# A change to a kernel

A Trainium2 kernel in Tile. Each change is traced through the code before it is run; then its result is given, and at the end why.

## The inputs

From the reference program:

~~~python
kernel_name = 'mk_perceiver_d1_seqx_r2_65d88d'
~~~

The reference program's inputs, by name, type and shape:

~~~text
x: float32 [1, 512, 512]
ctx_1024: float32 [1, 8192, 512]
L0_xattn_Wq: float32 [512, 1024]
L0_xattn_bq: float32 [1024]
L0_xattn_Wk: float32 [512, 1024]
L0_xattn_bk: float32 [1024]
L0_xattn_Wv: float32 [512, 1024]
L0_xattn_bv: float32 [1024]
L0_xattn_Wo: float32 [1024, 512]
L0_xattn_bo: float32 [512]
L0_attn_norm1_w: float32 [512]
L0_attn_norm2_w: float32 [512]
L0_attn_in_proj_w: float32 [2048, 512]
L0_attn_conv_w: float32 [1024, 1, 4]
L0_attn_conv_b: float32 [1024]
L0_attn_x_proj_w: float32 [64, 1024]
L0_attn_dt_proj_w: float32 [1024, 32]
L0_attn_dt_proj_b: float32 [1024]
L0_attn_A_log: float32 [1024, 16]
L0_attn_D: float32 [1024]
L0_attn_out_proj_w: float32 [512, 1024]
L0_attn_w1: float32 [2048, 512]
L0_attn_w3: float32 [2048, 512]
L0_attn_w2: float32 [512, 2048]
L0_ffn_router_w: float32 [16, 512]
L0_ffn_gate_up_w: float32 [16, 512, 1024]
L0_ffn_down_w: float32 [16, 512, 512]
L0_ffn_shared_gate_w: float32 [1024, 512]
L0_ffn_shared_up_w: float32 [1024, 512]
L0_ffn_shared_down_w: float32 [512, 1024]
~~~

## The kernel

This version passes the check below. Parts that the changes do not touch are left out, as marked.

~~~python
from contextlib import ExitStack
import concourse.bass as bass
import concourse.tile as tile
from concourse import mybir
from concourse.masks import make_identity
from concourse._compat import with_exitstack
F16 = mybir.dt.float16
F32 = mybir.dt.float32
AF = mybir.ActivationFunctionType
ALU = mybir.AluOpType
AX = mybir.AxisListType
PSUM = bass.MemoryType.PSUM
DRAM = bass.MemoryType.DRAM
P = 128
NQ = 512
DM = 512
NC4 = DM // P
NPAIR = 8
CH = 512
NCH = 8192 // CH
NT = CH // P
WS = 16.0
WF = 64.0
PSHIFT = 6.93
@with_exitstack
def perceiver_layer(ctx: ExitStack, tc: tile.TileContext, a: dict, out: bass.AP):
    nc = tc.nc
    const = ctx.enter_context(tc.tile_pool(name="const", bufs=1))
    scr = ctx.enter_context(tc.tile_pool(name="scr", bufs=1, space=DRAM))
    ident = const.tile([P, P], F32, name="ident")
    make_identity(nc, ident)
    x_sb = const.tile([P, 4, DM], F32, name="x_sb")
    nc.sync.dma_start(x_sb, a["x"])
    oT = const.tile([P, 2, NPAIR, NQ], F16, name="oT", tag="big16")
    oTh, oTl = oT[:, 0], oT[:, 1]
    ctx_d = [scr.tile([P, 2, NC4, CH], F16, name=f"ctx_d{c}") for c in range(NCH)]
    v_d = [
# ... lines 38 to 58 stand in the diff
        for i in range(4):
            nc.vector.bn_stats(st[:, i, :], src[:, i, :])
            nc.vector.bn_aggr(mv[:, i, :], st[:, i, :])
        return mv
    def layernorm(pool, dst, src, tag, eps=1e-5):
        mv = norm_stats(pool, src, tag)
        rs = pool.tile([P, 4], F32, name=f"rs_{tag}", tag="rs")
        nc.vector.tensor_scalar(rs, mv[:, :, 1], eps, None, ALU.add)
        nc.scalar.activation(rs, rs, AF.Sqrt)
        nc.vector.reciprocal(rs, rs)
        for i in range(4):
            nc.vector.tensor_scalar(
                dst[:, i, :], src[:, i, :], mv[:, i, 0:1], rs[:, i : i + 1], ALU.subtract, ALU.mult
            )
    def rmsnorm(pool, dst, src, tag, eps=1e-6):
        mv = norm_stats(pool, src, tag)
        ms = pool.tile([P, 4], F32, name=f"ms_{tag}", tag="ms")
        nc.vector.tensor_mul(ms, mv[:, :, 0], mv[:, :, 0])
        nc.vector.tensor_add(ms, ms, mv[:, :, 1])
        nc.vector.tensor_scalar(ms, ms, eps, None, ALU.add)
        nc.scalar.activation(ms, ms, AF.Sqrt)
        nc.vector.reciprocal(ms, ms)
        for i in range(4):
            nc.vector.tensor_scalar(dst[:, i, :], src[:, i, :], ms[:, i : i + 1], None, ALU.mult)
    def transpose_split(psp, tag, src, hi, lo, scale=None, full=None):
        for d in range(NC4):
            pt = psp.tile([P, NQ], F32, name=f"pt_{tag}", tag=tag)
            for i in range(4):
                nc.tensor.transpose(pt[:, i * P : (i + 1) * P], src[:, i, d * P : (d + 1) * P], ident)
            if scale is None:
                nc.scalar.copy(hi[:, d, :], pt)
                nc.vector.tensor_tensor(lo[:, d, :], pt, hi[:, d, :], ALU.subtract)
                if full is not None:
                    nc.scalar.copy(full[:, d, :], pt)
            else:
                sc = scale[:, d : d + 1]
                nc.scalar.activation(hi[:, d, :], pt, AF.Copy, scale=sc)
                nc.vector.scalar_tensor_tensor(lo[:, d, :], pt, sc, hi[:, d, :], ALU.mult, ALU.subtract)
    def split_dve(hi, lo, src):
        nc.vector.tensor_copy(hi, src)
        nc.vector.tensor_tensor(lo, src, hi, ALU.subtract)
    attn = ExitStack()
# ... lines 101 to 114 stand in the diff
        b = sb1.tile([P, 2, CH], F16, name=f"kb{i}")
        nc.gpsimd.memset(b[64:128], 0.0)
# ... lines 117 to 123 stand in the diff
    bq_sb = sb1.tile([P, NPAIR], F32, name="bq_sb")
    bk_sb = sb1.tile([P, NPAIR], F32, name="bk_sb")
    bv_sb = sb1.tile([P, NPAIR], F32, name="bv_sb")
    nc.sync.dma_start(bq_sb, a["bq"])
    nc.sync.dma_start(bk_sb, a["bk"])
    nc.sync.dma_start(bv_sb, a["bv"])
    nc.vector.tensor_scalar(bk_sb, bk_sb, WS, None, ALU.mult)
    def load_w(src, n, tag):
        st = sb2.tile([P, NC4, n], F32, name=f"wst_{tag}", tag="wst", bufs=1)
        nc.sync.dma_start(st, src)
        hi = sb2.tile([P, NC4, n], F16, name=f"wh_{tag}", tag=f"wh{tag}")
        lo = sb2.tile([P, NC4, n], F16, name=f"wl_{tag}", tag=f"wl{tag}")
        nc.scalar.activation(hi, st, AF.Copy, scale=WS)
        nc.vector.scalar_tensor_tensor(lo, st, WS, hi, ALU.mult, ALU.subtract)
        return hi, lo
    xTh = sb1.tile([P, NC4, NQ], F16, name="xTh")
    xTl = sb1.tile([P, NC4, NQ], F16, name="xTl")
    xn = sb2.tile([P, 4, DM], F32, name="xn", tag="runm", bufs=1)
    layernorm(sb1, xn, x_sb, "ln0")
    transpose_split(ps_j, "pj", xn, xTh, xTl)
    def mm3(ps, wh, wl, xh, xl, n, start=True, stop=True):
        for i in range(n):
            nc.tensor.matmul(ps, lhsT=wh(i), rhs=xh(i), start=start and i == 0, stop=False)
            nc.tensor.matmul(ps, lhsT=wh(i), rhs=xl(i), start=False, stop=False)
            nc.tensor.matmul(ps, lhsT=wl(i), rhs=xh(i), start=False, stop=stop and i == n - 1)
    def qproj(p):
        wh, wl = load_w(a["Wq"][p], P, "q")
        ps = ps_j.tile([P, NQ], F32, name=f"psq{p}", tag="pj")
        mm3(ps, lambda i: wh[:, i, :], lambda i: wl[:, i, :], lambda i: xTh[:, i, :], lambda i: xTl[:, i, :], NC4)
        q32 = sb2.tile([P, NQ], F32, name="q32", tag="t2k", bufs=2)
# ... lines 154 to 161 stand in the diff
            nc.sync.dma_start(qhh[64:128, hh, :], hl[s, 0, :])
            nc.sync.dma_start(qlm[0:64, hh, :], hl[s, 1, :])
        return qhh, qlm
# ... lines 165 to 171 stand in the diff
        nc.sync.dma_start(ctx_d[c], t)
        return t
    def ctx_load(c):
# ... lines 175 to 184 stand in the diff
        nc.vector.scalar_tensor_tensor(hl[:, 1, :], ps, bk, hl[:, 0, :], ALU.add, ALU.subtract)
        k = kpool.tile([P, 2, CH], F16, name="k")
        for hh in range(2):
# ... lines 188 to 226 stand in the diff
        nc.scalar.activation(r, pt[0:8, :], AF.Copy, bias=PSHIFT, scale=-1.0)
        for hh in range(2):
# ... lines 229 to 348 stand in the diff
    t1 = es.enter_context(tc.tile_pool(name="t1", bufs=1))
    wp = es.enter_context(tc.tile_pool(name="wp", bufs=3))
# ... lines 351 to 358 stand in the diff
    def accum(accs, xh, xl, w, n0, n, total):
        for j in range(n):
            k = n0 + j
            wh, wl = w[:, 0, j * 512 : j * 512 + 512], w[:, 1, j * 512 : j * 512 + 512]
            for i in range(4):
                sl = slice(i * P, (i + 1) * P)
                nc.tensor.matmul(accs[i], lhsT=xh(k)[:, sl], rhs=wh, start=k == 0, stop=False)
                nc.tensor.matmul(accs[i], lhsT=xh(k)[:, sl], rhs=wl, start=False, stop=False)
                nc.tensor.matmul(accs[i], lhsT=xl(k)[:, sl], rhs=wh, start=False, stop=k == total - 1)
    def block(ps, w, j, xh, xl):
        wr = w.rearrange("p x (b d m) -> p x b d m", b=2, d=NC4)
        mm3(ps, lambda i: wr[:, 0, j, i, :], lambda i: wr[:, 1, j, i, :], lambda i: xh[:, i, :], lambda i: xl[:, i, :], NC4)
    u_sb = t1.tile([P, 4, DM], F32, name="u_sb")
    hTh = t1.tile([P, NC4, NQ], F16, name="hTh")
    hTl = t1.tile([P, NC4, NQ], F16, name="hTl")
    h_sb = t1.tile([P, 4, DM], F32, name="h_sb")
    nw1 = t1.tile([P, NC4], F32, name="nw1")
    nw2 = t1.tile([P, NC4], F32, name="nw2")
    nc.sync.dma_start(nw1, a["nw1"])
    nc.sync.dma_start(nw2, a["nw2"])
    bo_bc = t1.tile([P, DM], F32, name="bo_bc")
    nc.sync.dma_start(bo_bc, a["bo"].to_broadcast((P, DM)))
    po = acc4("po")
    for i in range(4):
        w = piece("Wo", i)
        accum(po, lambda k: oTh[:, k, :], lambda k: oTl[:, k, :], w, 2 * i, 2, NPAIR)
    for i in range(4):
        nc.vector.scalar_tensor_tensor(x_sb[:, i, :], po[i], IW, x_sb[:, i, :], ALU.mult, ALU.add)
        nc.vector.tensor_add(x_sb[:, i, :], x_sb[:, i, :], bo_bc)
    layernorm(t1, u_sb, x_sb, "ln1")
    rmsnorm(t1, h_sb, u_sb, "rm1")
    transpose_split(psr, "pr", h_sb, hTh, hTl, scale=nw1)
    with tc.tile_pool(name="m1", bufs=1) as m1, tc.tile_pool(name="m2", bufs=2) as m2:
        cw = m1.tile([P, 8, 4], F32, name="cw")
        cb = m1.tile([P, 8], F32, name="cb")
        dtb = m1.tile([P, 8], F32, name="dtb")
        Dv = m1.tile([P, 8], F32, name="Dv")
        Av = m1.tile([P, 8, 16], F32, name="Av")
        for t, n in ((cw, "cw"), (cb, "cb"), (dtb, "dtb"), (Dv, "D"), (Av, "A")):
            nc.sync.dma_start(t, a[n])
        nc.scalar.activation(Av, Av, AF.Exp)
        nc.vector.tensor_scalar(Av, Av, -1.0, None, ALU.mult)
        xpf = m1.tile([P, 8, 64], F32, name="xpf")
        nc.sync.dma_start(xpf, a["xp"])
        xph = m1.tile([P, 8, 64], F16, name="xph")
        xpl = m1.tile([P, 8, 64], F16, name="xpl")
        nc.scalar.activation(xph, xpf, AF.Copy, scale=WF)
        nc.vector.scalar_tensor_tensor(xpl, xpf, WF, xph, ALU.mult, ALU.subtract)
        dtf = m1.tile([32, 1024], F32, name="dtf")
        nc.sync.dma_start(dtf, a["dtw"])
        dtw = m1.tile([P, 1024], F16, name="dtw")
        dtx = m1.tile([P, NQ], F16, name="dtx")
        nc.gpsimd.memset(dtw, 0.0)
        nc.gpsimd.memset(dtx, 0.0)
        nc.scalar.activation(dtw[0:32], dtf, AF.Copy, scale=WF)
        nc.vector.scalar_tensor_tensor(dtw[64:96], dtf, WF, dtw[0:32], ALU.mult, ALU.subtract)
        nc.scalar.copy(dtw[32:64], dtw[0:32])
        xin = const.tile([P, 8, NQ], F32, name="xin", tag="big16")
        yTh = m1.tile([P, 8, NQ], F16, name="yTh")
        yTl = m1.tile([P, 8, NQ], F16, name="yTl")
        for i in range(4):
            w = piece("inp", i)
            for j in range(2):
# ... lines 422 to 431 stand in the diff
                nc.scalar.activation(xin[:, eb, :], xc, AF.Silu, bias=cb[:, eb : eb + 1])
                split_dve(yTh[:, eb, :], yTl[:, eb, :], xin[:, eb, :])
        psd = psr.tile([64, NQ], F32, name="psd", tag="pr")
        mm3(psd, lambda i: xph[:, i, :], lambda i: xpl[:, i, :], lambda i: yTh[:, i, :], lambda i: yTl[:, i, :], 8)
        xd = m1.tile([64, NQ], F32, name="xd")
        nc.scalar.activation(xd, psd, AF.Copy, scale=IW)
        bc_d = scr.tile([32, NQ], F32, name="bc_d")
        nc.sync.dma_start(bc_d, xd[32:64])
        Bb = m1.tile([P, 16, NQ], F32, name="Bb")
        Cb = m1.tile([P, 16, NQ], F32, name="Cb")
        bc_f = bc_d.rearrange("(o n) t -> o (n t)", o=1)
        nc.sync.dma_start(Bb.rearrange("p n t -> p (n t)"), bc_f[:, 0 : 16 * NQ].to_broadcast((P, 16 * NQ)))
        nc.sync.dma_start(Cb.rearrange("p n t -> p (n t)"), bc_f[:, 16 * NQ :].to_broadcast((P, 16 * NQ)))
        nc.scalar.copy(dtx[0:32], xd[0:32])
        nc.vector.tensor_tensor(dtx[32:64], xd[0:32], dtx[0:32], ALU.subtract)
        nc.scalar.copy(dtx[64:96], dtx[0:32])
# ... lines 448 to 467 stand in the diff
                dA = m2.tile([P, 4, NQ], F32, name="dA")
                for n in range(4):
                    nc.scalar.activation(dA[:, n, :], dl, AF.Exp, scale=Av[:, b, 4 * q + n : 4 * q + n + 1])
                nc.gpsimd.memset(dA[:, :, 0:1], 0.0)
                hs = m2.tile([P, 4, NQ], F32, name="hs")
                nc.vector.tensor_tensor(
                    hs, Bb[:, 4 * q : 4 * q + 4, :], du.unsqueeze(1).to_broadcast((P, 4, NQ)), ALU.mult
                )
                hf = hs.rearrange("p n t -> p (n t)")
                nc.vector.tensor_tensor_scan(hf, dA.rearrange("p n t -> p (n t)"), hf, 0.0, ALU.mult, ALU.add)
# ... lines 478 to 490 stand in the diff
        px = acc4("px")
        for i in range(4):
            w = piece("outp", i)
            accum(px, lambda k: yTh[:, k, :], lambda k: yTl[:, k, :], w, 2 * i, 2, 8)
        for i in range(4):
            nc.vector.scalar_tensor_tensor(u_sb[:, i, :], px[i], IW, u_sb[:, i, :], ALU.mult, ALU.add)
    rmsnorm(t1, h_sb, u_sb, "rm2")
    transpose_split(psr, "pr", h_sb, hTh, hTl, scale=nw2)
    f2 = es.enter_context(tc.tile_pool(name="f2", bufs=2))
    def glu(pg, pu, gh, gl):
        s = f2.tile([P, NQ], F32, name="glus")
        nc.scalar.activation(s, pg, AF.Silu, scale=IW)
        nc.vector.scalar_tensor_tensor(s, pu, IW, s, ALU.mult, ALU.mult)
        nc.scalar.copy(gh, s)
        nc.vector.tensor_tensor(gl, s, gh, ALU.subtract)
    def ffn(accs, n, get, xh, xl, ng, total, w2):
        for i in range(n):
            (wa, ja), (wb, jb) = get(i)
            pg = psr.tile([P, NQ], F32, name="pg", tag="pr")
            block(pg, wa, ja, xh, xl)
            pu = psr.tile([P, NQ], F32, name="pu", tag="pr")
            block(pu, wb, jb, xh, xl)
            gh = f2.tile([P, NQ], F16, name="gh")
            gl = f2.tile([P, NQ], F16, name="gl")
            glu(pg, pu, gh, gl)
            wd, jd = w2(i)
            accum(accs, lambda k: gh, lambda k: gl, wd[:, :, jd * 512 : jd * 512 + 512], ng + i, 1, total)
    def cached(name):
        last = {}
        def get(i):
            if i // 2 not in last:
                last.clear()
                last[i // 2] = piece(name, i // 2)
            return last[i // 2], i % 2
        return get
    pm = acc4("pm")
    c1, c3, c2 = cached("w1"), cached("w3"), cached("w2")
    ffn(pm, 16, lambda i: (c1(i), c3(i)), hTh, hTl, 0, 16, c2)
    for i in range(4):
        nc.vector.tensor_add(x_sb[:, i, :], x_sb[:, i, :], u_sb[:, i, :])
        nc.vector.scalar_tensor_tensor(x_sb[:, i, :], pm[i], IW, x_sb[:, i, :], ALU.mult, ALU.add)
    layernorm(t1, h_sb, x_sb, "ln2")
    xfT = f2.tile([P, NC4, NQ], F32, name="xfT", bufs=1)
    transpose_split(psr, "pr", h_sb, hTh, hTl, full=xfT)
    rw = t1.tile([P, NC4, 16], F32, name="rw")
    nc.sync.dma_start(rw, a["rw"])
    io = t1.tile([P, 16], F32, name="io16")
    nc.gpsimd.iota(io, pattern=[[1, 16]], base=0, channel_multiplier=0, allow_small_or_imprecise_dtypes=True)
    wf = t1.tile([P, 4, 16], F32, name="wf")
    for i in range(4):
        pl = psr.tile([P, 16], F32, name="plg", tag="pr")
        for d in range(NC4):
            nc.tensor.matmul(pl, lhsT=xfT[:, d, i * P : (i + 1) * P], rhs=rw[:, d, :], start=d == 0, stop=d == 3)
        lg = f2.tile([P, 16], F32, name="lg")
        nc.vector.tensor_copy(lg, pl)
        mx = f2.tile([P, 8], F32, name="mx8")
        nc.vector.max(mx, lg)
        ix = f2.tile([P, 8], mybir.dt.uint32, name="ix8")
        nc.vector.max_index(ix, mx, lg)
        ixf = f2.tile([P, 8], F32, name="ixf")
        nc.vector.tensor_copy(ixf, ix)
        gt = f2.tile([P, 2], F32, name="gt")
        nc.scalar.activation(gt, mx[:, 0:2], AF.Sigmoid)
        nc.vector.tensor_scalar(wf[:, i, :], io, ixf[:, 0:1], gt[:, 0:1], ALU.is_equal, ALU.mult)
        w2t = f2.tile([P, 16], F32, name="w2t")
        nc.vector.tensor_scalar(w2t, io, ixf[:, 1:2], gt[:, 1:2], ALU.is_equal, ALU.mult)
        nc.vector.tensor_add(wf[:, i, :], wf[:, i, :], w2t)
    psh = acc4("psh")
    cg, cu, cd = cached("rsg"), cached("rsu"), cached("rsd")
    ffn(psh, 8, lambda i: (cg(i), cu(i)), hTh, hTl, 0, 8, cd)
    for i in range(4):
        nc.vector.scalar_tensor_tensor(x_sb[:, i, :], psh[i], IW, x_sb[:, i, :], ALU.mult, ALU.add)
    for e in range(16):
        pe = acc4(f"pe{e}")
        ce = {}
        def wgu(i):
            w = piece("gu", 4 * e + i)
            return (w, 0), (w, 1)
        def wdn(i):
            if i % 2 == 0:
                ce["w"] = piece("dn", 2 * e + i // 2)
            return ce["w"], i % 2
        ffn(pe, 4, wgu, hTh, hTl, 0, 4, wdn)
        for i in range(4):
            t = f2.tile([P, DM], F32, name="ye")
            nc.scalar.activation(t, pe[i], AF.Copy, scale=wf[:, i, e : e + 1])
            nc.vector.scalar_tensor_tensor(x_sb[:, i, :], t, IW, x_sb[:, i, :], ALU.mult, ALU.add)
    nc.sync.dma_start(out, x_sb)
    es.close()
_OUTS = [((P, 4, DM), "float32")]
def _arrange(i):
# ... lines 582 to 584 left out
    kt = lambda w, n: w.reshape(NC4, P, -1, n).transpose(2, 1, 0, 3)
    blk = lambda w: w.reshape(NC4, P, -1, P).transpose(1, 2, 0, 3).reshape(P, -1, 1024)
    row = lambda w: w.reshape(-1, P, DM).transpose(1, 0, 2).reshape(P, -1, 1024)
    gu = f("L0_ffn_gate_up_w").reshape(16, NC4, P, 2, 4, P).transpose(2, 0, 4, 3, 1, 5).reshape(P, -1, 1024)
    dn = f("L0_ffn_down_w").reshape(16, 4, P, DM).transpose(2, 0, 1, 3).reshape(P, -1, 1024)
    return {
        "x": f("x")[0].reshape(4, P, DM).transpose(1, 0, 2),
        "ctx": f("ctx_1024")[0].T.reshape(NC4, P, NCH, CH).transpose(2, 1, 0, 3),
        "Wq": kt(f("L0_xattn_Wq"), P),
        "Wk": kt(f("L0_xattn_Wk"), P),
        "Wv": kt(f("L0_xattn_Wv"), 256),
        "bq": col(f("L0_xattn_bq")),
        "bk": col(f("L0_xattn_bk")),
        "bv": col(f("L0_xattn_bv")),
        "bo": f("L0_xattn_bo").reshape(1, DM),
        "Wo": row(f("L0_xattn_Wo")),
        "nw1": col(f("L0_attn_norm1_w")),
        "nw2": col(f("L0_attn_norm2_w")),
        "inp": blk(f("L0_attn_in_proj_w").T),
        "cw": f("L0_attn_conv_w").reshape(8, P, 4).transpose(1, 0, 2),
        "cb": col(f("L0_attn_conv_b")),
        "xp": f("L0_attn_x_proj_w").T.reshape(8, P, 64).transpose(1, 0, 2),
# ... lines 607 to 610 left out
        "outp": row(f("L0_attn_out_proj_w").T),
        "w1": blk(f("L0_attn_w1").T),
        "w3": blk(f("L0_attn_w3").T),
        "w2": row(f("L0_attn_w2").T),
        "rw": f("L0_ffn_router_w").T.reshape(NC4, P, 16).transpose(1, 0, 2),
        "gu": gu,
        "dn": dn,
        "rsg": blk(f("L0_ffn_shared_gate_w").T),
        "rsu": blk(f("L0_ffn_shared_up_w").T),
        "rsd": row(f("L0_ffn_shared_down_w").T),
    }
def kernel(**inputs):
# ... lines 623 to 625 left out
    from concourse import mybir as _mybir
    from concourse.bass_utils import run_bass_kernel_spmd as _run
# ... lines 628 to 639 left out
~~~

## The check

Each version is built for the chip and then run in the instruction-level simulator with its race detector on. The run must end, and the outputs must be finite and agree with the reference within bounds. A version can fail by a data race, a semaphore race, a deadlock, NaN or inf, wrong values, a read of memory that it has not written, or a refusal by the build. The simulator fills memory that was never written with NaN and refuses most reads of bytes that still belong to an earlier tile. Tile gives a tile its slot at its first write; tiles of one tag take their slots in the order in which the code first writes them, while other ready work may be reordered; a deadlock over slots is found when the kernel is built. The race detector takes semaphore waits and drains, with what follows from them, as order. Queue order serves between TensorE's matmuls and transposes, except in the row-tile case below; on another engine it does not order a compute instruction's write after an earlier compute instruction's read, whatever the distance. It also counts as data races, when nothing orders them, two engines on one PSUM bank and 32-partition quadrant, reads included; two matmuls from different row tiles of one tiling mode into one bank and quadrant; and two Pool instructions in which different Q7 cores both read or both write the same 16 partitions, the cores being counted from each operand's start partition. A wait on an engine's compute instruction covers its earlier compute instructions. Most reads of SBUF or PSUM bytes last written under another tensor's name are refused, padding included.

## Change 1, to the kernel above

~~~diff
--- before.py
+++ after.py
@@ -38,21 +38,6 @@
         [scr.tile([P, NT, 4, 2, 64], F16, name=f"v_d{g}_{c}") for c in range(NCH)]
         for g in range(4)
     ]
-    def wscr(name, n):
-        return [scr.tile([P, 2, 1024], F16, name=f"{name}_{i}") for i in range(n)]
-    tail_w = {
-        "Wo": wscr("wo_d", 4),
-        "inp": wscr("inp_d", 8),
-        "outp": wscr("outp_d", 4),
-        "w1": wscr("w1_d", 8),
-        "w3": wscr("w3_d", 8),
-        "w2": wscr("w2_d", 8),
-        "rsg": wscr("rsg_d", 4),
-        "rsu": wscr("rsu_d", 4),
-        "rsd": wscr("rsd_d", 4),
-        "gu": wscr("gu_d", 64),
-        "dn": wscr("dn_d", 32),
-    }
     def norm_stats(pool, src, tag):
         st = pool.tile([P, 4, 6], F32, name=f"st_{tag}", tag="st")
         mv = pool.tile([P, 4, 2], F32, name=f"mv_{tag}", tag="mv")
@@ -101,14 +86,20 @@
     sb1 = attn.enter_context(tc.tile_pool(name="a1", bufs=1))
     sb2 = attn.enter_context(tc.tile_pool(name="a2", bufs=2))
     sb3 = attn.enter_context(tc.tile_pool(name="a3", bufs=3))
-    kpool = attn.enter_context(tc.tile_pool(name="kp", bufs=NCH + 3))
-    ps_s = attn.enter_context(tc.tile_pool(name="ps_s", bufs=2, space=PSUM))
+    kpool = attn.enter_context(tc.tile_pool(name="kp", bufs=NCH + 4))
+    ps_s = attn.enter_context(tc.tile_pool(name="ps_s", bufs=3, space=PSUM))
     ps_o = attn.enter_context(tc.tile_pool(name="ps_o", bufs=1, space=PSUM))
-    ps_j = attn.enter_context(tc.tile_pool(name="ps_j", bufs=3, space=PSUM))
+    ps_j = attn.enter_context(tc.tile_pool(name="ps_j", bufs=4, space=PSUM))
     onesblk = sb1.tile([P, 2, P], F32, name="onesblk")
     nc.gpsimd.memset(onesblk, 0.0)
     nc.gpsimd.memset(onesblk[:, 0, 0:64], 1.0)
     nc.gpsimd.memset(onesblk[:, 1, 64:128], 1.0)
+    ones16 = sb1.tile([P, 32], F16, name="ones16")
+    nc.gpsimd.memset(ones16, 1.0)
+    selblk = sb1.tile([P, P], F32, name="selblk")
+    nc.gpsimd.memset(selblk, 0.0)
+    for j in range(4):
+        nc.gpsimd.memset(selblk[32 * j : 32 * j + 1, (j // 2) * 64 : (j // 2) * 64 + 64], 1.0)
     NB = 3
     btiles = []
     for i in range(NB):
@@ -117,7 +108,7 @@
         nc.gpsimd.memset(b[64:65], WS * 8.0)
         btiles.append(b)
     qlms = []
-    for i in range(2):
+    for i in range(3):
         t = sb1.tile([P, 2, NQ], F16, name=f"qlm{i}")
         nc.gpsimd.memset(t[64:128], 0.0)
         qlms.append(t)
@@ -154,8 +145,8 @@
         nc.scalar.activation(q32, ps, AF.Identity, bias=bq_sb[:, p : p + 1], scale=1.0 / WS)
         hl = sb2.tile([P, 2, NQ], F16, name="qhl", tag="t2k", bufs=2)
         split_dve(hl[:, 0, :], hl[:, 1, :], q32)
-        qhh = sb2.tile([P, 2, NQ], F16, name="qhh")
-        qlm = qlms[p % 2]
+        qhh = sb2.tile([P, 2, NQ], F16, name="qhh", bufs=3)
+        qlm = qlms[p % 3]
         for hh in range(2):
             s = slice(hh * 64, hh * 64 + 64)
             nc.sync.dma_start(qhh[0:64, hh, :], hl[s, 0, :])
@@ -165,7 +156,7 @@
     def ctx_first(c):
         t = sb3.tile([P, 2, NC4, CH], F16, name="ctxc", tag="ctxc", bufs=2)
         for j in (0, 2):
-            f = sb2.tile([P, 2, CH], F32, name="cf", bufs=2)
+            f = sb2.tile([P, 2, CH], F32, name="cf", tag="p32", bufs=4)
             nc.sync.dma_start(f, a["ctx"][c][:, j : j + 2])
             nc.scalar.copy(t[:, 0, j : j + 2], f)
             nc.vector.tensor_tensor(t[:, 1, j : j + 2], f, t[:, 0, j : j + 2], ALU.subtract)
@@ -175,10 +166,15 @@
         t = sb3.tile([P, 2, NC4, CH], F16, name="ctxc", tag="ctxc", bufs=2)
         nc.sync.dma_start(t, ctx_d[c])
         return t
-    def kproj(p, c, ct, w):
+    def kproj_units(p, c, ct, w, ks):
         wh, wl = w
         ps = ps_j.tile([P, CH], F32, name="psk", tag="pj")
-        mm3(ps, lambda i: wh[:, i, :], lambda i: wl[:, i, :], lambda i: ct[:, 0, i, :], lambda i: ct[:, 1, i, :], NC4)
+        for i in range(NC4):
+            nc.tensor.matmul(ps, lhsT=wh[:, i, :], rhs=ct[:, 0, i, :], start=i == 0, stop=False)
+            nc.tensor.matmul(ps, lhsT=wh[:, i, :], rhs=ct[:, 1, i, :], start=False, stop=False)
+            nc.tensor.matmul(ps, lhsT=wl[:, i, :], rhs=ct[:, 0, i, :], start=False, stop=i == NC4 - 1)
+            if i < NC4 - 1:
+                yield 3
         hl = sb3.tile([P, 2, CH], F16, name="khl", bufs=2)
         bk = bk_sb[:, p : p + 1]
         nc.scalar.activation(hl[:, 0, :], ps, AF.Identity, bias=bk)
@@ -188,39 +184,49 @@
             s = slice(hh * 64, hh * 64 + 64)
             nc.sync.dma_start(k[0:64, hh, :], hl[s, 0, :])
             nc.sync.dma_start(k[64:128, hh, :], hl[s, 1, :])
-        return k
-    def vproj(g, c, ct, w):
+        ks[c] = k
+        yield 3
+    def vproj_units(g, c, ct, w, j):
         wh, wl = w
-        vs = sb3.tile([P, NT, 4, 2, 64], F16, name="vs", bufs=2)
-        for j in range(NT // 2):
-            ps = ps_j.tile([P, 2, 256], F32, name="psv", tag="pj")
-            for t in range(2):
-                sl = slice((2 * j + t) * P, (2 * j + t + 1) * P)
-                for i in range(NC4):
-                    nc.tensor.matmul(ps[:, t, :], lhsT=ct[:, 0, i, sl], rhs=wh[:, i, :], start=i == 0, stop=False)
-                    nc.tensor.matmul(ps[:, t, :], lhsT=ct[:, 0, i, sl], rhs=wl[:, i, :], start=False, stop=False)
-                    nc.tensor.matmul(ps[:, t, :], lhsT=ct[:, 1, i, sl], rhs=wh[:, i, :], start=False, stop=i == NC4 - 1)
-            pv = ps.rearrange("p t (h d) -> p t h d", d=64)
-            nc.scalar.copy(vs[:, 2 * j : 2 * j + 2, :, 0, :], pv)
-            nc.vector.tensor_tensor(
-                vs[:, 2 * j : 2 * j + 2, :, 1, :], pv, vs[:, 2 * j : 2 * j + 2, :, 0, :], ALU.subtract
-            )
-        nc.sync.dma_start(v_d[g][c], vs)
-    def smax(p, c, qhh, k, runm):
+        vs = sb3.tile([P, 2, 4, 2, 64], F16, name="vs", bufs=2)
+        ps = ps_j.tile([P, 2, 256], F32, name="psv", tag="pj")
+        for t in range(2):
+            sl = slice((2 * j + t) * P, (2 * j + t + 1) * P)
+            for i in range(NC4):
+                nc.tensor.matmul(ps[:, t, :], lhsT=ct[:, 0, i, sl], rhs=wh[:, i, :], start=i == 0, stop=False)
+                nc.tensor.matmul(ps[:, t, :], lhsT=ct[:, 0, i, sl], rhs=wl[:, i, :], start=False, stop=False)
+                nc.tensor.matmul(ps[:, t, :], lhsT=ct[:, 1, i, sl], rhs=wh[:, i, :], start=False, stop=i == NC4 - 1)
+                if i == 1 or (i == 3 and t == 0):
+                    yield 3
+        pv = ps.rearrange("p t (h d) -> p t h d", d=64)
+        nc.scalar.copy(vs[:, :, :, 0, :], pv)
+        nc.vector.tensor_tensor(vs[:, :, :, 1, :], pv, vs[:, :, :, 0, :], ALU.subtract)
+        nc.sync.dma_start(v_d[g][c][:, 2 * j : 2 * j + 2], vs)
+        yield 3
+    def smax_units(p, c, qhh, ks, runm):
+        k = ks[c]
         for hh in range(2):
             sf = sb3.tile([P, 4, CH], F16, name="sf", bufs=2)
             for qt in range(4):
                 ps = ps_j.tile([P, CH], F32, name="psx", tag="pj")
                 nc.tensor.matmul(ps, lhsT=qhh[:, hh, qt * P : (qt + 1) * P], rhs=k[:, hh, :], start=True, stop=True)
                 nc.scalar.activation(sf[:, qt, :], ps, AF.Copy, scale=1.0 / (8.0 * WS))
+                if qt < 3:
+                    yield 1
             r = runm[:, hh * 4 : hh * 4 + 4, :]
             if c == 0:
                 nc.vector.tensor_copy(r, sf)
             else:
                 nc.vector.tensor_tensor(r, r, sf, ALU.max)
-    def maxrow(p, runm, qlm):
+            yield 1
+    def maxrow_units(p, runm, qlm):
         m = sb2.tile([P, 8], F32, name="mx")
-        nc.vector.tensor_reduce(m, runm, axis=AX.X, op=ALU.max)
+        for hh in range(2):
+            r = runm[:, hh * 4 : hh * 4 + 4, :]
+            for w in (256, 128):
+                nc.vector.tensor_tensor(r[:, :, 0:w], r[:, :, 0:w], r[:, :, w : 2 * w], ALU.max)
+            nc.vector.tensor_reduce(m[:, hh * 4 : hh * 4 + 4], r[:, :, 0:128], axis=AX.X, op=ALU.max)
+        yield 0
         pt = ps_j.tile([P, P], F32, name="ptm", tag="pj")
         nc.tensor.transpose(pt[0:8, :], m, ident)
         r = sb2.tile([8, P], F16, name="mrow")
@@ -229,120 +235,219 @@
             nc.sync.dma_start(
                 qlm[64:65, hh, :].rearrange("o (a b) -> o a b", b=P), r[hh * 4 : hh * 4 + 4, :]
             )
+        state[p]["ready"] = True
+        yield 0
     bcount = [0]
-    def main_chunk(p, c, k, qhh, qlm, po, accs):
+    def main_load(p, c, ks):
         g, pp = p // 2, p % 2
         b = btiles[bcount[0] % NB]
         bcount[0] += 1
-        nc.sync.dma_start(b[0:64], k[0:64])
-        v = sb3.tile([P, NT, 2, 2, 64], F16, name="v")
+        nc.sync.dma_start(b[0:64], ks[c][0:64])
+        v = sb3.tile([P, NT, 2, 2, 64], F16, name="v", bufs=3)
         nc.sync.dma_start(v, v_d[g][c][:, :, 2 * pp : 2 * pp + 2])
-        for t in range(NT):
-            sl = slice(t * P, (t + 1) * P)
-            ps = ps_s.tile([P, 2, NQ], F32, name="pss")
-            for hh in range(2):
-                nc.tensor.matmul(ps[:, hh, :], lhsT=k[:, hh, sl], rhs=qhh[:, hh, :], start=True, stop=False)
-                nc.tensor.matmul(ps[:, hh, :], lhsT=b[:, hh, sl], rhs=qlm[:, hh, :], start=False, stop=True)
-            p32 = sb2.tile([P, 2, NQ], F32, name="p32")
-            ph = sb3.tile([P, 2, NQ], F16, name="ph")
-            pl = sb3.tile([P, 2, NQ], F16, name="pl")
-            sc = 1.0 / (8.0 * WS)
-            nc.scalar.activation(p32, ps, AF.Exp, scale=sc)
-            nc.scalar.activation(ph, ps, AF.Exp, scale=sc)
-            nc.vector.tensor_tensor(pl, p32, ph, ALU.subtract)
-            n = c * NT + t
-            eng, acc = (nc.gpsimd, accs[1]) if n % 3 == 2 else (nc.vector, accs[0])
-            if n == 0 or n == 2:
+        return b, v
+    def scores(n, st):
+        c, t = (n % NSTEP) // NT, n % NT
+        b, v = st["bv"][c]
+        k, qhh, qlm = st["ks"][c], st["q"][0], st["q"][1]
+        sl = slice(t * P, (t + 1) * P)
+        pss = []
+        for hh in range(2):
+            if n >= (NPAIR - 1) * NSTEP + 4 and hh:
+                ps = ps_j.tile([P, NQ], F32, name="psl2", tag="pj")
+            else:
+                ps = ps_s.tile([P, NQ], F32, name="pss")
+            pss.append(ps)
+            nc.tensor.matmul(ps, lhsT=k[:, hh, sl], rhs=qhh[:, hh, :], start=True, stop=False)
+            nc.tensor.matmul(ps, lhsT=b[:, hh, sl], rhs=qlm[:, hh, :], start=False, stop=True)
+        p32 = sb2.tile([P, 2, NQ], F32, name="p32", tag="p32", bufs=4)
+        ph = sb3.tile([P, 2, NQ], F16, name="ph", bufs=4)
+        pl = sb3.tile([P, 2, NQ], F16, name="pl", bufs=4)
+        sc = 1.0 / (8.0 * WS)
+        light = n >= (NPAIR - 1) * NSTEP
+        cast = light and n % 4 == 0
+        for hh in range(2):
+            nc.scalar.activation(p32[:, hh], pss[hh], AF.Exp, scale=sc)
+            if not cast:
+                nc.scalar.activation(ph[:, hh], pss[hh], AF.Exp, scale=sc)
+        if cast:
+            nc.vector.tensor_copy(ph, p32)
+        nc.vector.tensor_tensor(pl, p32, ph, ALU.subtract)
+        m = n % NSTEP
+        if not light:
+            eng, acc = (nc.gpsimd, st["acc"][1]) if m % 3 == 2 else (nc.vector, st["acc"][0])
+            if m == 0 or m == 2:
                 eng.tensor_copy(acc, p32)
             else:
                 eng.tensor_tensor(acc, acc, p32, ALU.add)
-            first, last = n == 0, n == NCH * NT - 1
-            for x, (vv, pv) in enumerate(((0, ph), (1, ph), (0, pl))):
-                for hh in range(2):
-                    nc.tensor.matmul(
-                        po[hh * 64 : hh * 64 + 64, :],
-                        lhsT=v[:, t, hh, vv, :],
-                        rhs=pv[:, hh, :],
-                        start=first and x == 0,
-                        stop=last and x == 2,
-                    )
+        return v, t, ph, pl
+    def av(n, st, x):
+        v, t, ph, pl = x
+        m = n % NSTEP
+        for x, (vv, pv) in enumerate(((0, ph), (1, ph), (0, pl))):
+            for hh in range(2):
+                nc.tensor.matmul(
+                    st["po"][hh * 64 : hh * 64 + 64, :],
+                    lhsT=v[:, t, hh, vv, :],
+                    rhs=pv[:, hh, :],
+                    start=m == 0 and x == 0,
+                    stop=m == NSTEP - 1 and x == 2,
+                )
+        if "l4" in st:
+            for j, mv in enumerate((ph[:, 0], pl[:, 0], ph[:, 1], pl[:, 1])):
+                nc.tensor.matmul(
+                    st["l4"][32 * j : 32 * j + 32, :],
+                    lhsT=ones16,
+                    rhs=mv,
+                    start=m == 0,
+                    stop=m == NSTEP - 1,
+                )
+    def main_end_l4(p, po, l4):
+        oc = sb2.tile([P, NQ], F32, name="oc", tag="t2k", bufs=2)
+        nc.vector.tensor_scalar(oc, po, 1.0 / WS, None, ALU.mult)
+        lsb = sb2.tile([P, NQ], F32, name="lsb", tag="t2k", bufs=2)
+        nc.scalar.copy(lsb, l4)
+        pl = ps_j.tile([P, NQ], F32, name="psl", tag="pj")
+        nc.tensor.matmul(pl, lhsT=selblk, rhs=lsb, start=True, stop=True)
+        rl = sb2.tile([P, NQ], F32, name="rl", tag="t2k", bufs=2)
+        nc.vector.reciprocal(rl, pl)
+        nc.vector.tensor_tensor(oc, oc, rl, ALU.mult)
+        nc.vector.tensor_scalar(oc, oc, bv_sb[:, p : p + 1], None, ALU.add)
+        split_dve(oTh[:, p, :], oTl[:, p, :], oc)
     def main_end(p, po, accs):
+        oc = sb2.tile([P, NQ], F32, name="oc", tag="t2k", bufs=2)
+        nc.vector.tensor_scalar(oc, po, 1.0 / WS, None, ALU.mult)
         nc.vector.tensor_tensor(accs[0], accs[0], accs[1], ALU.add)
+        yield
         pl = ps_j.tile([P, NQ], F32, name="psl", tag="pj")
         for hh in range(2):
             nc.tensor.matmul(pl, lhsT=onesblk[:, hh, :], rhs=accs[0][:, hh, :], start=hh == 0, stop=hh == 1)
         rl = sb2.tile([P, NQ], F32, name="rl", tag="t2k", bufs=2)
         nc.vector.reciprocal(rl, pl)
-        o32 = sb2.tile([P, NQ], F32, name="o32", tag="t2k", bufs=2)
-        nc.vector.scalar_tensor_tensor(o32, po, 1.0 / WS, rl, ALU.mult, ALU.mult)
-        nc.vector.tensor_scalar(o32, o32, bv_sb[:, p : p + 1], None, ALU.add)
-        split_dve(oTh[:, p, :], oTl[:, p, :], o32)
-    pieces = []
-    for name, n in (
-        ("Wo", 4), ("inp", 8), ("outp", 4), ("w1", 8), ("w3", 8), ("w2", 8),
-        ("rsg", 4), ("rsu", 4), ("rsd", 4), ("gu", 64), ("dn", 32),
-    ):
-        for i in range(n):
-            pieces.append((name, i))
-    pieces = iter(pieces)
-    def prep_piece():
-        nx = next(pieces, None)
-        if nx is None:
-            return
-        name, i = nx
-        for j in range(2):
-            sl = slice(j * 512, j * 512 + 512)
-            st = sb2.tile([P, 512], F32, name="pst", bufs=2)
-            nc.sync.dma_start(st, a[name][:, i, sl])
-            nc.gpsimd.tensor_scalar(st, st, WF, 0.0, ALU.mult, ALU.add)
-            hl = sb2.tile([P, 2, 512], F16, name="phl", bufs=2)
-            nc.gpsimd.tensor_copy(hl[:, 0, :], st)
-            nc.gpsimd.tensor_tensor(hl[:, 1, :], st, hl[:, 0, :], ALU.subtract)
-            nc.sync.dma_start(tail_w[name][i][:, :, sl], hl)
-    wk = load_w(a["Wk"][0], P, "k")
-    wv = load_w(a["Wv"][0], 256, "v")
-    q = qproj(0)
-    ks = []
-    runm = sb2.tile([P, 8, CH], F16, name="runm", bufs=1)
-    for c in range(NCH):
-        ct = ctx_first(c)
-        k = kproj(0, c, ct, wk)
-        vproj(0, c, ct, wv)
-        smax(0, c, q[0], k, runm)
-        ks.append(k)
-    maxrow(0, runm, q[1])
-    for p in range(NPAIR):
-        nxt = p + 1 < NPAIR
-        if nxt:
-            wk = load_w(a["Wk"][p + 1], P, "k")
-            nq = qproj(p + 1)
-            nks = []
-            runm = sb2.tile([P, 8, CH], F16, name="runm", bufs=1)
-            g = p // 2 + 1
-            if g < 4 and p % 2 == 0:
-                wv = load_w(a["Wv"][g], 256, "v")
-        po = ps_o.tile([P, NQ], F32, name="po")
-        accs = [sb2.tile([P, 2, NQ], F32, name=f"acc{i}", bufs=1) for i in range(2)]
-        for c in range(NCH):
-            main_chunk(p, c, ks[c], q[0], q[1], po, accs)
-            prep_piece()
-            if nxt:
-                ct = ctx_load(c)
-                k = kproj(p + 1, c, ct, wk)
-                smax(p + 1, c, nq[0], k, runm)
-                nks.append(k)
-                if g < 4 and (c % 2) == (p % 2):
-                    vproj(g, c, ct, wv)
+        nc.vector.tensor_tensor(oc, oc, rl, ALU.mult)
+        nc.vector.tensor_scalar(oc, oc, bv_sb[:, p : p + 1], None, ALU.add)
+        split_dve(oTh[:, p, :], oTl[:, p, :], oc)
+        yield
+    NSTEP = NCH * NT
+    state = [dict() for _ in range(NPAIR)]
+    LEAD = 2
+    def vsched(p, c):
+        return [p]
+    def filler():
+        side = []
+        wvs = {}
+        mr = None
+        def pump(k):
+            for _ in range(k):
+                while side:
+                    u = next(side[0], None)
+                    if u is None:
+                        side.pop(0)
+                        continue
+                    if u:
+                        yield u
+                        break
+        def flush():
+            while side:
+                for u in side.pop(0):
+                    yield u
+        nct = ctx_first(0)
+        for p in range(NPAIR):
+            st = state[p]
+            wk = load_w(a["Wk"][p], P, "k")
+            for g in (p // 2,) if p % 2 == 0 else ():
+                if g < 4:
+                    wvs[g] = load_w(a["Wv"][g], 256, "v")
+            st["q"] = qproj(p)
+            st["ks"] = [None] * NCH
+            runm = sb2.tile([P, 8, CH], F16, name="runm", tag="runm", bufs=1)
+            for c in range(NCH):
+                ct = nct
+                nxt = p * NCH + c + 1
+                if nxt < NPAIR * NCH:
+                    nct = ctx_first(nxt) if nxt < NCH else ctx_load(nxt % NCH)
+                gens = [kproj_units(p, c, ct, wk, st["ks"])]
+                for x in vsched(p, c):
+                    gens.append(vproj_units(x // 2, c, ct, wvs[x // 2], x % 2))
+                cost = 12 * len(gens) + 8
+                for gen in gens:
+                    for u in gen:
+                        yield u / cost
+                        for v in pump(1 if len(gens) > 1 else 2):
+                            yield v / cost
+                    if mr is not None and c == 1:
+                        for u in mr:
+                            yield 0
+                        mr = None
+                for x in vsched(p, c):
+                    vdone.add((x // 2, c, x % 2))
+                for v in flush():
+                    yield v / cost
+                if p and c == 0:
+                    mr = maxrow_units(p - 1, prevm, state[p - 1]["q"][1])
+                    yield next(mr)
+                side.append(smax_units(p, c, st["q"][0], st["ks"], runm))
+                yield None
+            prevm = runm
+        for u in flush():
+            yield u / 8
+        yield None
+        mr = maxrow_units(p, runm, st["q"][1])
+        yield next(mr)
+        yield 0.75
+        for u in mr:
+            yield 0
+        yield None
+    vdone = set()
+    PE = {mybir.EngineType.PE}
+    fill = filler()
+    done = [0.0]
+    def advance(cells):
+        while done[0] < cells:
+            u = next(fill, 1e9)
+            if u is None:
+                done[0] = float(int(done[0] + 1e-6) + 1 if done[0] - int(done[0]) > 1e-6 else int(done[0]))
             else:
-                for _ in range(3):
-                    prep_piece()
-        main_end(p, po, accs)
-        if nxt:
-            maxrow(p + 1, runm, nq[1])
-            ks, q = nks, nq
+                done[0] = min(done[0] + u, float(int(done[0]) + 1 - 1e-4)) if u < 1e8 else 1e9
+    with tc.manual_schedule(engines=PE):
+        advance(NCH + LEAD)
+        pend = []
+        for n in range(NPAIR * NSTEP):
+            p, m = n // NSTEP, n % NSTEP
+            st = state[p]
+            if m == 0:
+                assert st.get("ready")
+                st["po"] = ps_o.tile([P, NQ], F32, name="po")
+                if p == NPAIR - 1:
+                    st["l4"] = ps_j.tile([P, NQ], F32, name="l4", tag="pj")
+                else:
+                    st["acc"] = [sb2.tile([P, 2, NQ], F32, name=f"acc{i}", bufs=2 - i) for i in range(2)]
+                st["bv"] = {}
+            if m % NT == 0:
+                c = m // NT
+                for cc in (0, 1) if c == 0 else (c + 1,):
+                    if cc < NCH:
+                        assert {(p // 2, cc, 0), (p // 2, cc, 1)} <= vdone
+                        st["bv"][cc] = main_load(p, cc, st["ks"])
+            cur = scores(n, st)
+            tgt = lambda f: (p + 1) * NCH + LEAD + (m + f) / NT
+            advance(tgt(0.5))
+            lag = 2 if p == NPAIR - 1 and m > 2 else 1
+            while len(pend) >= lag:
+                av(*pend.pop(0))
+            if p and m == 0:
+                ender = main_end(p - 1, state[p - 1]["po"], state[p - 1]["acc"])
+                next(ender)
+            if p and m == 3:
+                next(ender)
+            advance(tgt(1.0))
+            pend.append((n, st, cur))
+        for x in pend:
+            av(*x)
+        main_end_l4(NPAIR - 1, st["po"], st["l4"])
     attn.close()
-    tail(tc, a, out, tail_w, const, scr, ident, x_sb, oTh, oTl, layernorm, rmsnorm, transpose_split, mm3, split_dve)
-def tail(tc, a, out, tail_w, const, scr, ident, x_sb, oTh, oTl, layernorm, rmsnorm, transpose_split, mm3, split_dve):
+    tail(tc, a, out, const, scr, ident, x_sb, oTh, oTl, layernorm, rmsnorm, transpose_split, mm3, split_dve)
+def tail(tc, a, out, const, scr, ident, x_sb, oTh, oTl, layernorm, rmsnorm, transpose_split, mm3, split_dve):
     nc = tc.nc
     IW = 1.0 / WF
     es = ExitStack()
@@ -351,8 +456,11 @@
     ps4 = es.enter_context(tc.tile_pool(name="ps4", bufs=1, space=PSUM))
     psr = es.enter_context(tc.tile_pool(name="psr", bufs=4, space=PSUM))
     def piece(name, i):
+        f = wp.tile([P, 1024], F32, name="wpf", tag="wpf", bufs=2)
+        nc.sync.dma_start(f, a[name][:, i, :])
         w = wp.tile([P, 2, 1024], F16, name="wpc", tag="wpc")
-        nc.sync.dma_start(w, tail_w[name][i])
+        nc.scalar.activation(w[:, 0], f, AF.Copy, scale=WF)
+        nc.vector.scalar_tensor_tensor(w[:, 1], f, WF, w[:, 0], ALU.mult, ALU.subtract)
         return w
     def acc4(tag):
         return [ps4.tile([P, DM], F32, name=f"{tag}{i}", tag=f"acc{i}") for i in range(4)]
@@ -422,10 +530,10 @@
                 eb = 2 * i + j
                 ps = psr.tile([P, NQ], F32, name="pxz", tag="pr")
                 block(ps, w, j, hTh, hTl)
-                xp = m2.tile([P, NQ + 3], F32, name="xp", tag="w2k", bufs=7)
+                xp = m2.tile([P, NQ + 3], F32, name="xp", tag="w2k", bufs=5)
                 nc.vector.memset(xp[:, 0:3], 0.0)
                 nc.scalar.activation(xp[:, 3:], ps, AF.Copy, scale=IW)
-                xc = m2.tile([P, NQ], F32, name="xc", tag="w2k", bufs=7)
+                xc = m2.tile([P, NQ], F32, name="xc", tag="w2k", bufs=5)
                 nc.vector.tensor_scalar(xc, xp[:, 0:NQ], cw[:, eb, 0:1], None, ALU.mult)
                 for q in range(1, 4):
                     nc.vector.scalar_tensor_tensor(xc, xp[:, q : q + NQ], cw[:, eb, q : q + 1], xc, ALU.mult, ALU.add)
@@ -448,20 +556,20 @@
         for b in range(8):
             pd = psr.tile([P, NQ], F32, name="pd", tag="pr")
             nc.tensor.matmul(pd, lhsT=dtw[:, b * P : (b + 1) * P], rhs=dtx, start=True, stop=True)
-            pre = m2.tile([P, NQ], F32, name="pre", tag="w2k", bufs=7)
+            pre = m2.tile([P, NQ], F32, name="pre", tag="w2k", bufs=5)
             nc.scalar.activation(pre, pd, AF.Identity, bias=dtb[:, b : b + 1], scale=IW)
-            ex = m2.tile([P, NQ], F32, name="ex", tag="w2k", bufs=7)
+            ex = m2.tile([P, NQ], F32, name="ex", tag="w2k", bufs=5)
             nc.scalar.activation(ex, pre, AF.Abs)
             nc.scalar.activation(ex, ex, AF.Exp, scale=-1.0)
-            u1 = m2.tile([P, NQ], F32, name="u1", tag="w2k", bufs=7)
+            u1 = m2.tile([P, NQ], F32, name="u1", tag="w2k", bufs=5)
             nc.vector.tensor_scalar(u1, ex, 1.0, None, ALU.add)
-            lg = m2.tile([P, NQ], F32, name="lgu", tag="w2k", bufs=7)
+            lg = m2.tile([P, NQ], F32, name="lgu", tag="w2k", bufs=5)
             nc.scalar.activation(lg, u1, AF.Ln)
             nc.vector.scalar_tensor_tensor(ex, u1, -1.0, ex, ALU.add, ALU.subtract)
             nc.vector.tensor_sub(lg, lg, ex)
-            dl = m2.tile([P, NQ], F32, name="dl", tag="w2k", bufs=7)
+            dl = m2.tile([P, NQ], F32, name="dl", tag="w2k", bufs=5)
             nc.vector.scalar_tensor_tensor(dl, pre, 0.0, lg, ALU.max, ALU.add)
-            du = m2.tile([P, NQ], F32, name="du", tag="w2k", bufs=7)
+            du = m2.tile([P, NQ], F32, name="du", tag="w2k", bufs=5)
             nc.vector.tensor_mul(du, dl, xin[:, b, :])
             py = psr.tile([P, NQ], F32, name="py", tag="pr")
             for q in range(4):
@@ -478,13 +586,13 @@
                 nc.vector.tensor_mul(hs, hs, Cb[:, 4 * q : 4 * q + 4, :])
                 for n in range(4):
                     nc.tensor.matmul(py, lhsT=ident, rhs=hs[:, n, :], start=q == 0 and n == 0, stop=q == 3 and n == 3)
-            y = m2.tile([P, NQ], F32, name="y", tag="w2k", bufs=7)
+            y = m2.tile([P, NQ], F32, name="y", tag="w2k", bufs=5)
             nc.vector.scalar_tensor_tensor(y, xin[:, b, :], Dv[:, b : b + 1], py, ALU.mult, ALU.add)
             if b % 2 == 0:
                 wz = piece("inp", 4 + b // 2)
             pz = psr.tile([P, NQ], F32, name="pz", tag="pr")
             block(pz, wz, b % 2, hTh, hTl)
-            zs = m2.tile([P, NQ], F32, name="zs", tag="w2k", bufs=7)
+            zs = m2.tile([P, NQ], F32, name="zs", tag="w2k", bufs=5)
             nc.scalar.activation(zs, pz, AF.Silu, scale=IW)
             nc.vector.tensor_mul(y, y, zs)
             split_dve(yTh[:, b, :], yTl[:, b, :], y)
~~~

### Trace

**Step 1. Inventory, in diff order.**
- `tail_w` and its DRAM scratch tiles are removed.
- Pools: `kp` goes from NCH+3 to NCH+4; PSUM `ps_s` 3, `ps_o` 1, `ps_j` 4. New constants are `ones16` and `selblk`.
- `qlms` becomes 3 tiles and `qhh` gets 3 buffers. `cf` moves to tag `p32`, bufs 4.
- `kproj`, `vproj`, `smax` and `maxrow` become generators. `vs` is halved and writes half of `v_d[g][c]`.
- `maxrow_units` folds runm from 512 to 256 to 128 before its reduce.
- `main_load`, `scores` and `av` replace `main_chunk`; `main_end` becomes a generator too, and `main_end_l4` is new. Tag `acc0` has 2 buffers and `acc1` has 1. `l4` and `psl2` take tag `pj`.
- `filler` and `advance` drive the work under `manual_schedule` for PE. `prep_piece` is gone.
- Tail: `piece` loads fp32 through `wpf` and splits it. Tag `w2k` drops from 7 to 5.

**Step 2. Space.** PSUM is 3+1+4 = 8 tiles of 2 KiB, exactly 8 banks.

SBUF during attention, in bytes:
- const: 512+8192+16384 = 25088.
- a1: onesblk 1024, ones16 64, selblk 512, kb 6144, qlm 6144, biases 96, xTh/xTl 8192, statistics 160; sum 22336.
- a2: wst 4096, k weights 4096, v weights 8192, q weights 4096, runm 8192, t2k 4096, qhh 6144, p32 16384, mx 64, mrow 512, acc 12288; sum 68160.
- a3: ctxc 16384, khl 4096, vs 4096, sf 8192, v 6144, ph 8192, pl 8192; sum 55296.
- kp: 20 × 2048 = 40960.

The total is 211840, against about 208 KiB.

SBUF in the tail:
- const 25088, t1 about 27456, wp 8192+12288 = 20480.
- m1: 736 for small tiles, 4096 xp, 7168 dt, 16384 yT, 2048 xd, 65536 Bb/Cb; sum 95968.
- m2: 5 × 2080 + 32768 = 43168.

The total is 212160, leaving about 700 bytes. Both fit, narrowly.

**Step 3. Is V complete before it is loaded?** `vsched` returns `[p]`, so pair 0 produces (g=0, j=0) and pair 1 produces (0, j=1). Main pair 0 starts after `advance(NCH + LEAD)` = 18 cells: pair 0 entire plus pair 1 cells 0 and 1. The assertion for cc 0 and 1 holds. At m=4, cc=2 is needed, and `advance(tgt(1.0))` at m=3 reached 16+2+1 = 19 cells. For pair 6, (3,cc,1) comes from fill pair 7, two cells ahead. For pair 7 everything is done. Both halves precede the read in code order on the same DRAM tile, so this closes.

**Step 4. Does the cell count drift?** A cell has 12+12 projection units plus 8 smax units over `cost` 32. The clip `int(done[0]) + 1 - 1e-4` keeps it under the next integer and `None` rounds up, so integers are reached only at a cell's end. At the tail of the fill, 128 becomes 129 after the flush, then 0.75, then the rest of maxrow, then 130. Main pair 6 at m=63 asks for 130, and `state[7]["ready"]` is set before that `None`. For pair 0, maxrow finishes in cell (1,1), before 18. The ready assertions hold.

**Step 5. runm has one buffer.** Smax for (p-1, 15) is flushed in cell (p,0). Then `next(mr)` emits all reads of `prevm`. Only afterwards does the appended smax for (p,0) run and first-write the new runm. No cycle arises. The folds keep the maxima in columns 0 to 127 and `r[:, :, 0:128]` reads those; `m` gets four columns per head, 8 in all.

**Step 6. k, q and b rotation.** At main (p, chunk c) the live k tiles run from cell 16p+c to 16p+c+18, which is 19 against 20 slots. At m=56 the fill reaches pair p+2 and writes `qlms[(p+2)%3]`, last used by pair p-1. `b` for c+1 reuses that of c-2, whose score matmuls are already emitted. For `v`, chunks c-1 (pending av), c and c+1 are live, 3 slots. At a pair change chunk 15 is pending while 0 and 1 load, again 3. ctxc holds the current and next chunk.

**Step 7. Could fixed PE order lock PSUM slots?** At most one projection tile is incomplete while psx tiles come and go, leaving three slots. In pair 7 `l4` stays for all 64 steps, with the fill exhausted, leaving three for psl and psl2. `po` has one buffer: at m=0 the last av of the old pair is popped, then `main_end` copies it to `oc`; the new po is first written at m=1. Old acc1 is read at m=0 and the new one written at m=2; acc0 has two slots until the matmul at m=3. `oc` waits in t2k from m=0 to m=3, with qproj near m=56, so `rl` finds a slot. In `main_end_l4`, rl takes lsb's slot after its matmul. With lag 2, three ph/pl pairs are live against four slots. Nothing waits in a ring.

**Step 8. l4 arithmetic and legality.** Four matmuls write partitions 32j to 32j+31, K=128, each in its own quadrant, so each `start` clears only its own bits. All 128 rows are written before `scalar.copy(lsb, l4)`. `selblk` picks rows 0 and 32 for output partitions 0 to 63, and rows 64 and 96 for the rest: ph sum plus pl sum per head. On cast steps ph comes from p32, and pl follows from it. Row tiles are all the same.

**Step 9. Is selblk a Pool race?** `memset(selblk, 0.0)` covers partition 32 with core 2; `memset(selblk[32:33], ...)` counts core 0 from its own start. Queue order would not serve; the Trainium skill says consecutive Pool instructions are no barrier between Q7 cores (GPSIMD Engine Reference). The writes overlap in one tile, and Tile tracks write-after-write in the tile's history and emits the wait on the producer. The order thus comes from that semaphore. Some doubt remains, as the emitted wait is not printed.

**Step 10. psv bank.** Group t=0 ends before t=1's `start` clears bits. The skill page on PSUM says bits, not data, are cleared, so t=0's result stays.

**Step 11. Tail.** `piece` reads `a[name][:, i, :]`, writes w[:,0] on ACT, and w[:,1] on DVE as WF·f − hi: the layout accum and block read. Up to three wpc tiles are held, slots 3; wpf is freed after the split. In w2k, pre, ex, u1, lg and dl fill five slots; du follows once pre, ex, u1 or lg is released, none of which needs du. y and zs precede the next pre. No lock.

**Step 12. Weighing.** No certain fault was found. The riskiest new access is the partition-offset Pool memset on selblk, closed by Tile's write-after-write wait; next is the margin of about 700 bytes in the tail. The forecast is a pass.

Verdict before the run: it passes the check (chance of passing: 77 in 100).

### Result

The version passed the check.

## Why change 1 passed

A near version read memory that it had not written, or went out of bounds:

~~~text
RuntimeError: Attempt to read data for sbuf tensor oT_67 (id: 8) accessed memory that's uninitialized
~~~

From that version to this one (the hunks that bear on the fault; 4 others are left out):

~~~diff
--- before.py
+++ after.py
@@ -419,9 +436,9 @@
             while len(pend) >= lag:
                 av(*pend.pop(0))
-                if m == 0:
-                    ender = main_end(p - 1, state[p - 1]["po"], state[p - 1]["acc"])
-                    next(ender)
-                if m == 3 and p:
-                    next(ender)
+            if p and m == 0:
+                ender = main_end(p - 1, state[p - 1]["po"], state[p - 1]["acc"])
+                next(ender)
+            if p and m == 3:
+                next(ender)
             advance(tgt(1.0))
             pend.append((n, st, cur))
~~~

The fragile place is the two-part `main_end`. Only its second half, after the bare `yield`, runs `split_dve(oTh[:, p, :], oTl[:, p, :], oc)`. The driver must therefore call `next(ender)` at m == 3 of every later pair.

In pair 7, `lag = 2 if p == NPAIR - 1 and m > 2 else 1` gives lag 2 at m = 3. The pop at m = 2 emptied `pend` and the step then appended one entry, so its length is 1 and `while len(pend) >= lag` runs zero times. This version puts `if p and m == 3:` outside that loop, so the second half for pair 6 is still emitted. Pair 7 is written by `main_end_l4`, so all eight columns of `oT` are filled.

The near version kept the m == 3 call inside the loop. Pairs 1 to 6 used lag 1 and worked, but for p = 7 the call was skipped and `oT[:, :, 6, :]` was never written. The tail's `accum` over "Wo" reads every k from 0 to 7. The message names `oT_67` as uninitialized but not the column; column 6 follows from the code. The deciding rule, every byte written before it is read, comes from the check and the message.

On a chip. No chip run of this version is shown, and a pass in the simulator leaves that open.

The trace in hindsight. The forecast was right. Step 7 came nearest: it followed `main_end` over m=0 to m=3, but for slots only. It never tested whether the m == 3 call is reached in pair 7, where lag is 2 and `pend` holds one entry, so the real risk was left open. The byte totals recount to 211840 and 212160. The pass settles the space margin of Step 2, the assertions and slot waits of Steps 3 to 7, and, for the simulator only, the Pool order that Step 9 took from an unprinted wait.

To carry over. When a software-pipelined driver calls a generator's later half at a fixed step, check that the call is reached on every trip, above all where a changed lag makes the surrounding pop loop run zero times, and count the final writes of each output column.
